# A change to a kernel

A Trainium2 kernel in raw Bass for eight cores. Each change is traced through the code before it is run; then its result is given, and at the end why.

## The inputs

From the reference program:

~~~python
kernel_name = 'mk_prb_d1_jaxref_1024_e9edbc'
def setup_inputs(seed: int = 0):
    np.random.seed(seed)
    _w = jnp.asarray
    def _L0_attn_setup():
        import jax, jax.numpy as jnp
        import numpy as np
        import math
        B, T, DIM = (4, 2048, 1024)
        N_HEADS, HEAD_DIM = (8, 128)
        WINDOW = 16
        EPS = 1e-06
        NEG = -1000000000.0
        def _alibi_slopes(n_heads):
            r = 2.0 ** (-8.0 / n_heads)
            return jnp.asarray([r ** i for i in range(n_heads)], dtype=jnp.float32)
        def _rms_norm(x, w, eps):
            var = jnp.mean(jnp.square(x), axis=-1, keepdims=True)
            return x * jax.lax.rsqrt(var + eps) * w
        key = jax.random.key(seed)
        ks = jax.random.split(key, 7)
        s = 1.0 / math.sqrt(DIM)
        return {'x': jax.random.normal(ks[0], (B, T, DIM), dtype=jnp.float32), 'wq': jax.random.normal(ks[1], (DIM, N_HEADS * HEAD_DIM), dtype=jnp.float32) * s, 'wk': jax.random.normal(ks[2], (DIM, N_HEADS * HEAD_DIM), dtype=jnp.float32) * s, 'wv': jax.random.normal(ks[3], (DIM, N_HEADS * HEAD_DIM), dtype=jnp.float32) * s, 'wo': jax.random.normal(ks[4], (N_HEADS * HEAD_DIM, DIM), dtype=jnp.float32) * s, 'q_norm_w': jnp.ones((N_HEADS * HEAD_DIM,), dtype=jnp.float32), 'k_norm_w': jnp.ones((N_HEADS * HEAD_DIM,), dtype=jnp.float32)}
    _L0_attn_in = _L0_attn_setup()
    def _L0_ffn_setup():
        import jax, jax.numpy as jnp
        import numpy as np
        B, S, H, F, E = (8, 2048, 1024, 4096, 8)
        INIT_LAMBDA = 0.2
        key = jax.random.key(seed)
        ks = jax.random.split(key, 12)
        std = 0.02
        return {'hidden_states': jax.random.normal(ks[0], (B, S, H), jnp.float32), 'gate_w1': jax.random.normal(ks[1], (H, H), jnp.float32) * 0.01, 'gate_b1': jnp.zeros((H,), jnp.float32), 'gate_w2': jax.random.normal(ks[2], (E, H), jnp.float32) * 0.01, 'gate_b2': jnp.full((E,), INIT_LAMBDA, jnp.float32), 'W1': jax.random.normal(ks[3], (F, H), jnp.float32) * std, 'b1': jax.random.normal(ks[4], (F,), jnp.float32) * std, 'W2': jax.random.normal(ks[5], (H, F), jnp.float32) * std, 'b2': jax.random.normal(ks[6], (H,), jnp.float32) * std, 'TW1': jax.random.normal(ks[7], (E, F, H), jnp.float32) * std, 'Tb1': jax.random.normal(ks[8], (E, F), jnp.float32) * std, 'TW2': jax.random.normal(ks[9], (E, H, F), jnp.float32) * std, 'Tb2': jax.random.normal(ks[10], (E, H), jnp.float32) * std}
    _L0_ffn_in = _L0_ffn_setup()
    _d = {
        "L0_attn_x": _L0_attn_in["x"],
        "L0_attn_wq": _L0_attn_in["wq"],
        "L0_attn_wk": _L0_attn_in["wk"],
        "L0_attn_wv": _L0_attn_in["wv"],
        "L0_attn_wo": _L0_attn_in["wo"],
        "L0_attn_q_norm_w": _L0_attn_in["q_norm_w"],
        "L0_attn_k_norm_w": _L0_attn_in["k_norm_w"],
        "L0_ffn_gate_w1": _L0_ffn_in["gate_w1"],
        "L0_ffn_gate_b1": _L0_ffn_in["gate_b1"],
        "L0_ffn_gate_w2": _L0_ffn_in["gate_w2"],
        "L0_ffn_gate_b2": _L0_ffn_in["gate_b2"],
        "L0_ffn_W1": _L0_ffn_in["W1"],
        "L0_ffn_b1": _L0_ffn_in["b1"],
        "L0_ffn_W2": _L0_ffn_in["W2"],
        "L0_ffn_b2": _L0_ffn_in["b2"],
        "L0_ffn_TW1": _L0_ffn_in["TW1"],
        "L0_ffn_Tb1": _L0_ffn_in["Tb1"],
        "L0_ffn_TW2": _L0_ffn_in["TW2"],
        "L0_ffn_Tb2": _L0_ffn_in["Tb2"],
    }
    _x0 = _d["L0_attn_x"]
    _d["L0_attn_x"] = jax.random.normal(jax.random.fold_in(jax.random.key(seed), 1), (4, 4096, 1024), dtype=_x0.dtype)
    del _x0
    return _d
~~~

## The kernel

This version passes the check below. Parts that the changes do not touch are left out, as marked.

~~~python
import math
import numpy as np
import ml_dtypes
from contextlib import ExitStack
import concourse.bass as bass
import concourse.mybir as mybir
from concourse.bass_utils import run_bass_kernel_spmd
F32 = mybir.dt.float32
BF16 = mybir.dt.bfloat16
AF = mybir.ActivationFunctionType
ALU = mybir.AluOpType
AX = mybir.AxisListType
BF = ml_dtypes.bfloat16
B, T, D = 4, 4096, 1024
OWN = 2048
NH, HD = 8, 128
FF = 4096
E = 8
NEG = -1e9
HALO = 16
XC = OWN + HALO
QB = 112
NB = 19
NU = 2 * NB
NX = 33
C_QW, C_KW, C_GB1, C_GW2, C_GB2, C_B1, C_TB1, C_B2, C_TB2, C_EPS = 0, 8, 16, 24, 88, 96, 128, 384, 392, 456
NCF = 460
B_ID, B_ONE, B_AL, B_AL0 = 0, 128, 256, 1280
NCB = 2304
S_ST, S_MV, S_LN, S_RS, S_HS, S_HB, S_PR, S_GR, S_G, S_MB1, S_MB2, S_NM, S_Z, S_RZ = (
    0, 72, 84, 90, 96, 160, 168, 232, 240, 248, 280, 288, 304, 320)
NSM = 336
def block_rows(b):
    return QB if b < NB - 1 else OWN - QB * (NB - 1)
def build_program():
    nc = bass.Bass("TRN2", target_bir_lowering=False, dynamic_dma_scratch_size=2048)
    def din(name, shape, dtype=F32):
        return nc.dram_tensor(name, list(shape), dtype, kind="ExternalInput").ap()
    x_d = din("x", (T, D))
    xh_d = din("xh", (HALO, D))
    xt_d = din("xt", (D, OWN))
    gw_d = din("gw", (8, 128, D))
    wq_d = din("wq", (8, 128, D))
    wk_d = din("wk", (8, 128, D))
    wv_d = din("wv", (2, 128, 4096))
    wo_d = din("wo", (8, 128, D))
    s1_d = din("s1", (16, 9, 128, 2048))
# ... lines 48 to 51 left out
    out_d = nc.dram_tensor("out", [D, OWN], F32, kind="ExternalOutput").ap()
    stack = ExitStack()
    def sb(name, cols, dtype=BF16):
        return stack.enter_context(nc.sbuf_tensor(name, [128, cols], dtype))[:]
    cf = sb("cf_s", NCF, F32)
    onesf = sb("onesf_s", 128, F32)
    cb = sb("cb_s", NCB)
    sm = sb("small", NSM, F32)
    XN = sb("xn", 8 * XC)
    A = [sb("baseA", 4096), sb("baseB", 4096)]
    R = [sb("ring0", 4096), sb("ring1", 4096), sb("ring2", 4096)]
    WQ = sb("wq_s", 8192)
    WK = sb("wk_s", 8192)
    WV = sb("wv_s", 8192)
    QY = sb("qy", 8 * OWN)
    KH = sb("kh", 8 * XC)
    GM = sb("gm", 10240)
    T1 = sb("tmp1", 4096)
    psb = [stack.enter_context(nc.psum_tensor("ps%d" % i, [128, 512], F32))[:] for i in range(8)]
    ps4 = [None, None]
    ident = cb[:, B_ID:B_ID + 128]
    ones = cb[:, B_ONE:B_ONE + 128]
    xn3 = XN.rearrange("p (k t) -> p k t", t=XC)
    qy3 = QY.rearrange("p (h t) -> p h t", t=OWN)
    kh3 = KH.rearrange("p (h t) -> p h t", t=XC)
# ... lines 77 to 85 left out
    OFF_RING = {3: 5, 4: 3, 5: 4, 6: 6, 7: 7, 8: 8, 12: 5, 13: 3, 14: 4, 15: 6, 19: 5, 20: 3, 21: 4,
                25: 9, 26: 10, 30: 9, 31: 10, 35: 9, 36: 10, 40: 9, 41: 10,
                48: 11, 49: 12, 53: 11, 54: 12, 58: 11, 59: 12, 63: 11, 67: 11, 71: 11, 75: 11}
    ON_RING = [n for n in range(128) if n not in OFF_RING]
    SLOT1 = [OFF_RING[n] if n in OFF_RING else (ON_RING.index(n) - len(ON_RING)) % 3 for n in range(128)]
    def before1(n):
        held = [k for k in range(n) if SLOT1[k] == SLOT1[n]]
        return held[-1] if held else None
    def turn1(n):
        return SLOT1[:n + 1].count(SLOT1[n])
    def block1(n):
        return slots1[SLOT1[n]]
# ... lines 98 to 112 left out
    FIVE = 80
    def slot2(n):
        return n % 4 if n < FIVE else (n - FIVE + 4) % 5
    SLOT2 = [slot2(n) for n in range(256)]
    def before2(n):
        held = [k for k in range(n) if SLOT2[k] == SLOT2[n]]
        return held[-1] if held else None
    def turn2(n):
        return SLOT2[:n + 1].count(SLOT2[n])
    wo = [WQ[:, 6144:7168], WQ[:, 7168:8192]]
    sq = [T1[:, i * 512:(i + 1) * 512] for i in range(2)]
    sqh = T1[:, 1024:1152]
    rl = T1[:, 1280:1312].bitcast(F32)
    rbh = T1[:, 1312:1344].bitcast(F32)
    rb = [T1[:, 1536:2560].bitcast(F32), T1[:, 2560:3584].bitcast(F32)]
    vt = [WQ[:, i * 512:(i + 1) * 512] for i in range(4)]
    pr = [WQ[:, 2048 + i * 512: 2048 + (i + 1) * 512] for i in range(4)]
    pt = [WQ[:, 4096 + i * 448: 4096 + (i + 1) * 448] for i in range(3)]
    names = (["d_x%d" % i for i in range(6)] + ["d_gw%d" % i for i in range(8)]
             + ["d_cf", "d_id", "d_cb", "d_wq", "d_wk", "d_wv", "d_base0", "d_base1"]
             + ["d_blk%d" % i for i in range(13)]
             + ["d_b20", "d_b21"] + ["d_s2%d" % i for i in range(5)]
             + ["d_xr%d" % i for i in range(4)] + ["d_st%d" % i for i in range(4)] + ["d_wo0", "d_wo1"]
             + ["v_st", "v_ag", "v_xn", "v_hb", "v_pr", "v_gr", "v_g", "v_mb", "v_merge", "v_kh", "v_khs",
                "v_scale", "v_max", "v_rz", "v_prob", "v_ptc", "v_out",
                "a_ln", "a_rs", "a_tr", "a_relu", "a_proj", "a_sq", "a_sqh", "a_lnh", "a_rbh", "a_ln1", "a_rb",
                "a_vt", "a_exp", "a_y", "a_gelu",
                "t_tr", "t_gate", "t_g", "t_proj", "t_kh", "t_ssqh", "t_ssq", "t_v", "t_s", "t_pt", "t_y",
                "t_f1", "t_f2", "t_fin"])
    S = {n: stack.enter_context(nc.semaphore(n)) for n in names}
    def c(i, n=1):
        return cf[:, i:i + n]
    def s(i, n=1):
        return sm[:, i:i + n]
    def gate_cols(ch):
        return xn3[:, :, HALO + 512 * ch: HALO + 512 * (ch + 1)] if ch < 4 else xo[ch % 2]
    def x_rows(i):
        return 128 if i < 32 else HALO
    LN_ORDER = list(range(16)) + [32] + list(range(16, 32))
    AFTER = {t: k for k, t in enumerate(LN_ORDER)}
    GW_FIRST = {8: 5}
    def load_block1(q, n):
        p, e = n // 8, n % 8
        if e == 0 and p >= 2:
            q.wait_ge(S["v_merge"], 8 * (p - 1))
            q.dma_start(out=base1[p % 2], in_=s1_d[p, 0]).then_inc(S["d_base%d" % (p % 2)], 16)
        if 3 <= n < 6:
            q.wait_ge(S["v_xn"], (30, 32, 33)[n - 3])
        if n in (25, 26):
            q.wait_ge(S["t_proj"], 32)
        if n in (48, 49):
            q.wait_ge(S["t_ssq"], 8)
        if n == 6:
            q.wait_ge(S["t_tr"], NX)
        if before1(n) is not None:
            q.wait_ge(S["v_merge"], before1(n) + 1)
        q.dma_start(out=block1(n), in_=s1_d[p, 1 + e]).then_inc(S["d_blk%d" % SLOT1[n]], 16)
    def sync_prog(q):
        q.dma_start(out=cb[:, 0:256], in_=cb_d[:, 0:256]).then_inc(S["d_id"], 16)
        for k, t in enumerate(LN_ORDER):
            if k == 1:
                q.dma_start(out=cf, in_=cf_d).then_inc(S["d_cf"], 16)
            if k in GW_FIRST:
                q.wait_ge(S["d_gw%d" % GW_FIRST[k]], 16)
            if k >= 6:
                q.wait_ge(S["v_xn"], k - 5)
            src = x_d[t * 128:(t + 1) * 128, :] if t < 32 else xh_d
            q.dma_start(out=xs[k % 6][0:x_rows(t), :], in_=src).then_inc(S["d_x%d" % (k % 6)], 16)
# ... lines 181 to 191 left out
        for g in range(32):
            if g < 2:
                q.wait_ge(S["v_merge"], 120)
            else:
                q.wait_ge(S["v_merge"], 128 + 8 * (g - 1))
            q.dma_start(out=base2[g % 2], in_=s2_d[g, 0]).then_inc(S["d_b2%d" % (g % 2)], 16)
            for e in range(8):
                n = 8 * g + e
                if n < 2:
                    q.wait_ge(S["v_merge"], 126)
                elif n < 4:
                    q.wait_ge(S["v_merge"], 128)
                elif n == FIVE:
                    q.wait_ge(S["t_f1"], 28)
                else:
                    q.wait_ge(S["v_merge"], 128 + before2(n) + 1)
                q.dma_start(out=ring2[SLOT2[n]], in_=s2_d[g, 1 + e]).then_inc(S["d_s2%d" % SLOT2[n]], 16)
    def gpsimd_prog(q):
        q.wait_ge(S["d_x2"], 16)
        for o in range(8):
            q.dma_start(out=gw[:, o * 1024:(o + 1) * 1024], in_=gw_d[o]).then_inc(S["d_gw%d" % o], 16)
        for h in range(8):
            q.wait_ge(S["v_xn"], 6 + h)
            q.dma_start(out=WQ[:, h * 1024:(h + 1) * 1024], in_=wq_d[h]).then_inc(S["d_wq"], 16)
        for h in range(8):
            q.wait_ge(S["v_xn"], 15 + h)
            q.dma_start(out=WK[:, h * 1024:(h + 1) * 1024], in_=wk_d[h]).then_inc(S["d_wk"], 16)
        for hf in range(2):
            for k in range(4):
                q.wait_ge(S["v_xn"], 25 + 4 * hf + k)
                q.dma_start(out=WV[:, hf * 4096 + k * 1024: hf * 4096 + (k + 1) * 1024],
                            in_=wv_d[hf][:, k * 1024:(k + 1) * 1024]).then_inc(S["d_wv"], 16)
        for ht in range(8):
            if ht < 2:
# ... lines 226 to 229 left out
    def merge1(v, n):
        p, e = n // 8, n % 8
        if e == 0:
            v.wait_ge(S["d_base%d" % (p % 2)], 16 * (p // 2 + 1))
        v.wait_ge(S["d_blk%d" % SLOT1[n]], 16 * turn1(n))
        if n == 0:
            v.wait_ge(S["v_g"], 1)
        else:
            v.wait_ge(S["v_merge"], n)
        dst = base1[p % 2]
        if e == 7:
            dst = m1[p]
            if p == 5:
                v.wait_ge(S["t_ssq"], 8)
            if p == 11:
                v.wait_ge(S["t_v"], NU)
            if p == 12:
                v.wait_ge(S["t_y"], NU)
        v.scalar_tensor_tensor(dst, block1(n), s(S_G + e), base1[p % 2],
                               op0=ALU.mult, op1=ALU.add).then_inc(S["v_merge"], 1)
    def merge2(v, n):
        g, e = n // 8, n % 8
        if e == 0:
            v.wait_ge(S["d_b2%d" % (g % 2)], 16 * (g // 2 + 1))
        v.wait_ge(S["d_s2%d" % SLOT2[n]], 16 * turn2(n))
        v.wait_ge(S["v_merge"], 128 + n)
        dst = base2[g % 2]
        if e == 7:
            dst = m2[g % NM2]
            if g in (4, 5):
                v.wait_ge(S["t_s"], NU)
            if g in (6, 7):
                v.wait_ge(S["t_f1"], 24)
            if g >= NM2:
                v.wait_ge(S["t_f2"], g - NM2 + 1)
        v.scalar_tensor_tensor(dst, ring2[SLOT2[n]], s(S_G + e), base2[g % 2],
                               op0=ALU.mult, op1=ALU.add).then_inc(S["v_merge"], 1)
    def ln_stats(v, k):
        t = LN_ORDER[k]
        rows, j = x_rows(t), k % 6
        v.wait_ge(S["d_x%d" % j], 16 * (k // 6 + 1))
        src = xs[j]
        for hf in range(2):
            v.bn_stats(sm[0:rows, S_ST + j * 12 + hf * 6: S_ST + j * 12 + (hf + 1) * 6],
                       src[0:rows, hf * 512:(hf + 1) * 512]).then_inc(S["v_st"], 1)
        v.wait_ge(S["v_st"], 2 * (k + 1))
        v.bn_aggr(sm[0:rows, S_MV + 2 * j: S_MV + 2 * j + 2],
                  sm[0:rows, S_ST + j * 12: S_ST + (j + 1) * 12]).then_inc(S["v_ag"], 1)
    def ln_norm(v, k):
        t = LN_ORDER[k]
        rows, j = x_rows(t), k % 6
        v.wait_ge(S["a_rs"], k + 1)
        if k >= 4:
            v.wait_ge(S["t_tr"], k - 3)
        v.tensor_scalar(xnb[k % 4][0:rows, :], xs[j][0:rows, :], sm[0:rows, S_MV + 2 * j: S_MV + 2 * j + 1],
                        sm[0:rows, S_RS + j: S_RS + j + 1],
                        op0=ALU.subtract, op1=ALU.mult).then_inc(S["v_xn"], 1)
    def scale_rows(v, r):
        is_k, ch = r // 4, r % 4
        v.wait_ge(S["a_rb"], r + 1)
        for hf in range(2):
            if is_k:
                dst = kh3[:, 4 * hf:4 * hf + 4, HALO + 512 * ch: HALO + 512 * (ch + 1)]
            else:
                dst = qy3[:, 4 * hf:4 * hf + 4, 512 * ch: 512 * (ch + 1)]
            v.tensor_tensor(dst, dst, rb[r % 2].unsqueeze(1).to_broadcast([128, 4, 512]),
                            op=ALU.mult).then_inc(S["v_scale"], 1)
    OUT_AFTER = (8, 11, 14, 17, 21, 25, 29, 31)
    def merge_biases(v):
        v.tensor_copy(s(S_MB1, 32), c(C_B1, 32)).then_inc(S["v_mb"], 1)
        v.tensor_copy(s(S_MB2, 8), c(C_B2, 8)).then_inc(S["v_mb"], 1)
        for e in range(E):
            v.wait_ge(S["v_mb"], 2 * e + 1)
            v.scalar_tensor_tensor(s(S_MB1, 32), c(C_TB1 + 32 * e, 32), s(S_G + e), s(S_MB1, 32),
                                   op0=ALU.mult, op1=ALU.add).then_inc(S["v_mb"], 1)
            v.wait_ge(S["v_mb"], 2 * e + 2)
            v.scalar_tensor_tensor(s(S_MB2, 8), c(C_TB2 + 8 * e, 8), s(S_G + e), s(S_MB2, 8),
                                   op0=ALU.mult, op1=ALU.add).then_inc(S["v_mb"], 1)
    def vector_prog(v):
        v.wait_ge(S["d_cf"], 16)
        ln_stats(v, 0)
        for k in range(NX):
            if k + 1 < NX:
                ln_stats(v, k + 1)
            ln_norm(v, k)
        v.wait_ge(S["a_relu"], 64)
        v.tensor_reduce(s(S_HB, 8), s(S_HS, 64).rearrange("p (o c) -> p o c", c=8), AX.X, ALU.add).then_inc(S["v_hb"], 1)
        v.wait_ge(S["v_hb"], 1)
        v.tensor_tensor(s(S_PR, 64).rearrange("p (o e) -> p o e", e=8), c(C_GW2, 64).rearrange("p (o e) -> p o e", e=8),
                        s(S_HB, 8).unsqueeze(2).to_broadcast([128, 8, 8]), op=ALU.mult).then_inc(S["v_pr"], 1)
        v.wait_ge(S["t_g"], 1)
        v.tensor_reduce(s(S_GR, 8), psb[6][:, 0:64].rearrange("p (o e) -> p e o", e=8), AX.X, ALU.add).then_inc(S["v_gr"], 1)
        v.wait_ge(S["v_gr"], 1)
        v.scalar_tensor_tensor(s(S_G, 8), s(S_GR, 8), 1.0 / T, c(C_GB2, 8),
                               op0=ALU.mult, op1=ALU.add).then_inc(S["v_g"], 1)
        n = 0
        for r in range(8):
            for _ in range((8, 6, 6, 5, 5, 4, 4, 5)[r]):
                merge1(v, n)
                n += 1
            scale_rows(v, r)
            if r == 4:
                v.wait_ge(S["v_merge"], 22)
                v.wait_ge(S["a_sqh"], 1)
                v.tensor_tensor(kh3[:, :, 0:HALO], psb[6][:, 0:128].rearrange("p (h t) -> p h t", t=HALO),
                                c(C_KW, 8).unsqueeze(2).to_broadcast([128, 8, HALO]),
                                op=ALU.mult).then_inc(S["v_kh"], 1)
                v.wait_ge(S["a_rbh"], 1)
                v.wait_ge(S["v_kh"], 1)
                v.tensor_tensor(kh3[:, :, 0:HALO], kh3[:, :, 0:HALO],
                                rbh.unsqueeze(1).to_broadcast([128, 8, HALO]), op=ALU.mult).then_inc(S["v_khs"], 1)
            if r == 5:
                merge_biases(v)
        for i in range(NU + 2):
            if i < NU:
                b = i // 2
                nq = block_rows(b)
                nk = nq + HALO
                v.wait_ge(S["t_s"], i + 1)
                if i >= 4:
                    v.wait_ge(S["a_exp"], 4 * (i - 3))
                v.tensor_reduce(sm[0:nq, S_NM + 4 * (i % 4): S_NM + 4 * (i % 4) + 4],
                                psb[2 + i % 2].rearrange("p (h t) -> p h t", t=128)[0:nq, :, 0:nk],
                                AX.X, ALU.max, negate=True).then_inc(S["v_max"], 1)
                merge1(v, n)
                n += 1
# ... lines 356 to 358 left out
                v.wait_ge(S["a_exp"], 4 * (i + 1))
                v.reciprocal(rz, z).then_inc(S["v_rz"], 1)
                v.wait_ge(S["v_rz"], i + 1)
                v.tensor_tensor(pv, pv, rz.unsqueeze(2).to_broadcast([nq, 4, nk]),
                                op=ALU.mult).then_inc(S["v_prob"], 1)
            if i >= 2:
                j = i - 2
# ... lines 366 to 387 left out
    def ln_rstd(a, k):
        t = LN_ORDER[k]
        rows, j = x_rows(t), k % 6
        a.wait_ge(S["v_ag"], k + 1)
        a.activation(sm[0:rows, S_LN + j: S_LN + j + 1], sm[0:rows, S_MV + 2 * j + 1: S_MV + 2 * j + 2], AF.Ln,
                     bias=cf[0:rows, C_EPS:C_EPS + 1]).then_inc(S["a_ln"], 1)
        a.wait_ge(S["a_ln"], k + 1)
        a.activation(sm[0:rows, S_RS + j: S_RS + j + 1], sm[0:rows, S_LN + j: S_LN + j + 1], AF.Exp,
                     scale=-0.5).then_inc(S["a_rs"], 1)
    def turn(a, k):
        t = LN_ORDER[k]
        a.wait_ge(S["t_tr"], k + 1)
        bank = psb[k % 2].bitcast(BF16)
        if t == 32:
            dst, src = xn3[:, :, 0:HALO], bank[:, 0:128].rearrange("p (k t) -> p k t", t=HALO)
        else:
            src = bank.rearrange("p (k t) -> p k t", t=128)
            dst = gate_cols(t // 4)[:, :, (t % 4) * 128:(t % 4 + 1) * 128]
            if t >= 24:
                a.wait_ge(S["t_gate"], 8 * (t // 4 - 1))
        a.activation(dst, src, AF.Copy).then_inc(S["a_tr"], 1)
    def scalar_prog(a):
        a.preload_act_table_set("natural_log_exp_and_others")
# ... lines 411 to 417 left out
        for ch in range(8):
            for o in range(8):
# ... lines 420 to 427 left out
                k = 8 * ch + o
                a.wait_ge(S["t_gate"], k + 1)
                bank = psb[2 + k % 4]
                a.activation(bank, bank, AF.Relu, bias=c(C_GB1 + o),
                             accum_out=s(S_HS + o * 8 + ch)).then_inc(S["a_relu"], 1)
        k = 0
        for r in range(8):
            is_k, ch = r // 4, r % 4
            if r == 4:
                a.wait_ge(S["v_merge"], 22)
            for h in range(8):
                a.wait_ge(S["t_proj"], k + 1)
                bank = psb[k % 4]
                if is_k:
                    dst = kh3[:, h, HALO + 512 * ch: HALO + 512 * (ch + 1)]
                else:
                    dst = qy3[:, h, 512 * ch: 512 * (ch + 1)]
                a.activation(sq[k % 2], bank, AF.Square, scale=1.0 / 32.0).then_inc(S["a_sq"], 1)
                a.activation(dst, bank, AF.Copy, scale=c((C_KW if is_k else C_QW) + h)).then_inc(S["a_proj"], 1)
                k += 1
                if k == 34:
                    a.wait_ge(S["t_kh"], 1)
                    a.activation(sqh, psb[6][:, 0:128], AF.Square, scale=1.0 / 32.0).then_inc(S["a_sqh"], 1)
                if k == 37:
                    a.wait_ge(S["t_ssqh"], 1)
                    a.activation(rl, psb[7][:, 0:HALO], AF.Ln, bias=c(C_EPS + 1)).then_inc(S["a_lnh"], 1)
                    a.wait_ge(S["a_lnh"], 1)
                    a.activation(rbh, rl, AF.Exp, scale=-0.5).then_inc(S["a_rbh"], 1)
            a.wait_ge(S["t_ssq"], r + 1)
            sums = psb[4 + r % 2]
            a.activation(sums, sums, AF.Ln, bias=c(C_EPS + 1)).then_inc(S["a_ln1"], 1)
            a.wait_ge(S["a_ln1"], r + 1)
            if r >= 2:
                a.wait_ge(S["v_scale"], 2 * (r - 1))
            if is_k:
                a.activation(rb[r % 2], sums, AF.Exp, scale=-0.5).then_inc(S["a_rb"], 1)
            else:
                a.activation(rb[r % 2], sums, AF.Exp, scale=-0.5, bias=c(C_EPS + 2)).then_inc(S["a_rb"], 1)
        a.wait_ge(S["v_merge"], 42)
        for i in range(NU + 3):
            if i < NU:
                nq = block_rows(i // 2)
                nk = nq + HALO
                a.wait_ge(S["v_max"], i + 1)
                if i >= 4:
                    a.wait_ge(S["t_pt"], i - 3)
                for j in range(4):
                    a.activation(pr[i % 4][0:nq, j * 128: j * 128 + nk], psb[2 + i % 2][0:nq, j * 128: j * 128 + nk],
                                 AF.Exp, bias=sm[0:nq, S_NM + 4 * (i % 4) + j: S_NM + 4 * (i % 4) + j + 1],
                                 accum_out=sm[0:nq, S_Z + 4 * (i % 4) + j: S_Z + 4 * (i % 4) + j + 1]
                                 ).then_inc(S["a_exp"], 1)
                a.wait_ge(S["t_v"], i + 1)
                a.activation(vt[i % 4][0:nk, :], psb[i % 2][0:nk, :], AF.Copy).then_inc(S["a_vt"], 1)
            if i >= 3:
                j = i - 3
                b, hf = j // 2, j % 2
                nq = block_rows(b)
                a.wait_ge(S["t_y"], j + 1)
                a.activation(qy3[:, 4 * hf:4 * hf + 4, QB * b: QB * b + nq],
                             psb[6 + j % 2][:, 0:448].rearrange("p (h t) -> p h t", t=QB)[:, :, 0:nq],
                             AF.Copy).then_inc(S["a_y"], 1)
        a.preload_act_table(AF.Gelu_apprx_tanh)
        a.wait_ge(S["v_mb"], 18)
        for f in range(24):
            a.wait_ge(S["t_f1"], f + 1)
# ... lines 493 to 497 left out
        for ch in range(4):
# ... lines 499 to 502 left out
        def load_x(ht, ch):
            a.dma_start(out=xr[ch], in_=xt_d[ht * 128:(ht + 1) * 128, ch * 512:(ch + 1) * 512]
                        ).then_inc(S["d_xr%d" % ch], 16)
        for ch in range(4):
# ... lines 507 to 516 left out
        for ch in range(4):
            a.wait_ge(S["d_st%d" % ch], 16 * 8)
    def turn_tile(t_, k):
        t = LN_ORDER[k]
        rows = x_rows(t)
        t_.wait_ge(S["v_xn"], k + 1)
        if k >= 2:
            t_.wait_ge(S["a_tr"], k - 1)
        bank = psb[k % 2].bitcast(BF16)
        for kt in range(8):
            mm = t_.transpose(bank[:, kt * rows:(kt + 1) * rows], xnb[k % 4][0:rows, kt * 128:(kt + 1) * 128],
                              ident[0:rows, 0:rows])
        mm.then_inc(S["t_tr"], 1)
    def f1_weights(f):
        return m1[f // 2][:, (f % 2) * 1024:(f % 2 + 1) * 1024]
    def attn_values(t_, i):
        b, hf = i // 2, i % 2
        nq = block_rows(b)
        nk = nq + HALO
        if i >= 2:
            t_.wait_ge(S["a_vt"], i - 1)
        else:
            t_.wait_ge(S["a_proj"], 61 + i)
        for kt in range(8):
            mm = t_.matmul(psb[i % 2][0:nk, :], xn3[:, kt, QB * b: QB * b + nk],
                           WV[:, hf * 4096 + kt * 512: hf * 4096 + (kt + 1) * 512], start=(kt == 0), stop=(kt == 7))
        mm.then_inc(S["t_v"], 1)
        if i >= 2:
            t_.wait_ge(S["a_exp"], 4 * (i - 1))
        else:
            t_.wait_ge(S["a_proj"], 63 + i)
        t_.wait_ge(S["v_scale"], 8 + 2 * ((QB * b + nq - 1) // 512 + 1))
        al = (B_AL0 if b == 0 else B_AL) + hf * 512
        pS = psb[2 + i % 2]
        t_.matmul(pS[0:nq, :], ident[0:nq, 0:nq], cb[0:nq, al:al + 512], start=True, stop=False)
        for j in range(4):
            h = 4 * hf + j
            mm = t_.matmul(pS[0:nq, j * 128: j * 128 + nk], qy3[:, h, QB * b: QB * b + nq],
                           kh3[:, h, QB * b: QB * b + nk], start=False, stop=(j == 3))
        mm.then_inc(S["t_s"], 1)
    def attn_turn(t_, i):
        nq = block_rows(i // 2)
        nk = nq + HALO
        t_.wait_ge(S["v_prob"], i + 1)
        if i >= 2:
            t_.wait_ge(S["v_ptc"], i - 1)
        else:
            t_.wait_ge(S["a_rb"], 7 + i)
        bank = psb[4 + i % 2].bitcast(BF16)
        for j in range(4):
            mm = t_.transpose(bank[0:nk, j * QB: j * QB + nq], pr[i % 4][0:nq, j * 128: j * 128 + nk],
                              ident[0:nq, 0:nq])
        mm.then_inc(S["t_pt"], 1)
    def attn_apply(t_, i):
        nq = block_rows(i // 2)
        nk = nq + HALO
        t_.wait_ge(S["v_ptc"], i + 1)
        t_.wait_ge(S["a_vt"], i + 1)
        if i >= 2:
            t_.wait_ge(S["a_y"], i - 1)
        bank = psb[6 + i % 2]
        for j in range(4):
            mm = t_.matmul(bank[:, j * QB: j * QB + nq], vt[i % 4][0:nk, j * 128:(j + 1) * 128],
                           pt[i % 3][0:nk, j * QB: j * QB + nq], start=True, stop=True)
        mm.then_inc(S["t_y"], 1)
    def tensor_prog(t_):
        t_.wait_ge(S["d_id"], 16)
# ... lines 584 to 586 left out
        for ch in range(8):
            for o in range(8):
# ... lines 589 to 591 left out
                if o == 0:
                    t_.wait_ge(S["a_tr"], 4 * (ch + 1) + (ch >= 4))
                if k >= 4:
                    t_.wait_ge(S["a_relu"], k - 3)
                cols = gate_cols(ch)
                for kt in range(8):
                    mm = t_.matmul(psb[2 + k % 4], gw[:, o * 1024 + kt * 128: o * 1024 + (kt + 1) * 128],
                                   cols[:, kt, :], start=(kt == 0), stop=(kt == 7))
                mm.then_inc(S["t_gate"], 1)
                if o % 2 == 0:
                    for _ in range(2 if ch == 3 and o == 0 else 1):
                        if nt < NX:
                            turn_tile(t_, nt)
                            nt += 1
        t_.wait_ge(S["v_pr"], 1)
        t_.wait_ge(S["d_cf"], 32)
        t_.matmul(psb[6][:, 0:64], onesf, s(S_PR, 64), start=True, stop=True).then_inc(S["t_g"], 1)
        t_.wait_ge(S["a_tr"], NX)
        t_.wait_ge(S["a_relu"], 64)
        t_.wait_ge(S["d_wq"], 128)
        k = 0
        for r in range(8):
            is_k, ch = r // 4, r % 4
            wt = WK if is_k else WQ
            for h in range(8 + 1):
                if h < 8:
                    if k == 32:
                        t_.wait_ge(S["d_wk"], 128)
                    if k >= 4:
                        t_.wait_ge(S["a_proj"], k - 3)
                    for kt in range(8):
                        mm = t_.matmul(psb[k % 4], wt[:, h * 1024 + kt * 128: h * 1024 + (kt + 1) * 128],
                                       xn3[:, kt, HALO + 512 * ch: HALO + 512 * (ch + 1)],
                                       start=(kt == 0), stop=(kt == 7))
                    mm.then_inc(S["t_proj"], 1)
                    k += 1
                if h >= 1:
                    j = 8 * r + h - 1
                    t_.wait_ge(S["a_sq"], j + 1)
                    if h == 1 and r >= 2:
                        t_.wait_ge(S["a_rb"], r - 1)
                    mm = t_.matmul(psb[4 + r % 2], ones, sq[j % 2], start=(h == 1), stop=(h == 8))
                if k == 33 and h == 0:
                    t_.wait_ge(S["v_gr"], 1)
                    for hh in range(8):
                        for kt in range(8):
                            mm = t_.matmul(psb[6][:, hh * HALO:(hh + 1) * HALO],
                                           WK[:, hh * 1024 + kt * 128: hh * 1024 + (kt + 1) * 128],
                                           xn3[:, kt, 0:HALO], start=(kt == 0), stop=(kt == 7))
                    mm.then_inc(S["t_kh"], 1)
                if k == 36 and h == 3:
                    t_.wait_ge(S["a_sqh"], 1)
                    for hh in range(8):
                        mh = t_.matmul(psb[7][:, 0:HALO], ones, sqh[:, hh * HALO:(hh + 1) * HALO],
                                       start=(hh == 0), stop=(hh == 7))
                    mh.then_inc(S["t_ssqh"], 1)
            mm.then_inc(S["t_ssq"], 1)
        t_.wait_ge(S["d_wv"], 128)
        t_.wait_ge(S["d_cb"], 16)
        t_.wait_ge(S["v_khs"], 1)
        t_.wait_ge(S["a_rb"], 7)
        for i in range(NU + 3):
            if i < NU:
                attn_values(t_, i)
            if 2 <= i < NU + 2:
                attn_turn(t_, i - 2)
            if i >= 3:
                attn_apply(t_, i - 3)
        t_.wait_ge(S["v_ptc"], NU)
        t_.wait_ge(S["a_y"], NU)
        for f in range(24):
            t_.wait_ge(S["v_merge"], 8 * (f // 2 + 1))
            if f >= 2:
                t_.wait_ge(S["a_gelu"], 4 * (f - 1))
            w = f1_weights(f)
            for kt in range(8):
                for ch in range(4):
                    mm = t_.matmul(psb[4 * (f % 2) + ch], w[:, kt * 128:(kt + 1) * 128],
                                   xn3[:, kt, HALO + 512 * ch: HALO + 512 * (ch + 1)],
                                   start=(kt == 0), stop=(kt == 7))
            mm.then_inc(S["t_f1"], 1)
        for ch in range(4):
            for f in range(24, 32):
                j = f - 24
                if ch == 0:
                    t_.wait_ge(S["v_merge"], 8 * (f // 2 + 1))
                    t_.wait_ge(S["a_gelu"], 92 if j < 4 else 96)
                    if j < 4:
                        t_.wait_ge(S["a_gelu"], 92)
# ... lines 681 to 728 left out
_NC_CACHE = {}
def _mask(first):
    q = np.arange(QB)[:, None]
    k = np.arange(128)[None, :]
    rel = k - HALO - q
    bad = (rel > 0) | (rel < -16)
    if first:
        bad = bad | (k < HALO)
    m = np.zeros((128, NH * 128), dtype=np.float32)
    for h in range(NH):
        m[0:QB, h * 128:(h + 1) * 128] = np.where(bad, NEG, (0.5 ** h) * rel)
    return m
def kernel(**inputs):
# ... lines 742 to 744 left out
    def f(k):
        return np.asarray(inputs[k], dtype=np.float32)
    def tiles(w, n):
        kk, mm = w.shape
        w = w.reshape(kk // 128, 128, n, mm // n)
        return np.ascontiguousarray(w.transpose(2, 1, 0, 3)).reshape(n, 128, (kk // 128) * (mm // n))
    def cols(v_):
        return v_.reshape(-1, 128).T
# ... lines 753 to 775 left out
    cfv[:, C_EPS + 2] = -0.5 * math.log(HD)
    shared = {
        "gw": tiles(f("L0_ffn_gate_w1").T, 8),
        "wq": tiles(f("L0_attn_wq"), 8), "wk": tiles(f("L0_attn_wk"), 8),
        "wv": tiles(f("L0_attn_wv"), 2), "wo": tiles(f("L0_attn_wo"), 8),
        "s1": s1, "s2": s2, "cf": cfv, "onesf": np.ones((128, 128), dtype=np.float32),
    }
    in_maps = []
    for core in range(8):
# ... lines 785 to 800 left out
    for core in range(8):
# ... lines 802 to 805 left out
~~~

## The check

Each version is built for the chip and then run in the instruction-level simulator with its race detector on. The run must end, and the outputs must be finite and agree with the reference within bounds. A version can fail by a data race, a semaphore race, a deadlock, NaN or inf, wrong values, a read of memory that it has not written, or a refusal by the build. The simulator fills memory that was never written with NaN and refuses most reads of bytes that still belong to an earlier tile. The race detector takes semaphore waits and drains, with what follows from them, as order. Queue order serves between TensorE's matmuls and transposes, except in the row-tile case below; on another engine it does not order a compute instruction's write after an earlier compute instruction's read, whatever the distance. It also counts as data races, when nothing orders them, two engines on one PSUM bank and 32-partition quadrant, reads included; two matmuls from different row tiles of one tiling mode into one bank and quadrant; and two Pool instructions in which different Q7 cores both read or both write the same 16 partitions, the cores being counted from each operand's start partition. A wait on an engine's compute instruction covers its earlier compute instructions. Most reads of SBUF or PSUM bytes last written under another tensor's name are refused, padding included.

## Change 1, to the kernel above

~~~diff
--- before.py
+++ after.py
@@ -30,6 +30,7 @@
 S_ST, S_MV, S_LN, S_RS, S_HS, S_HB, S_PR, S_GR, S_G, S_MB1, S_MB2, S_NM, S_Z, S_RZ = (
     0, 72, 84, 90, 96, 160, 168, 232, 240, 248, 280, 288, 304, 320)
 NSM = 336
+S_CW, S_SS, S_SL, S_SR = S_ST, S_ST + 8, S_ST + 12, S_ST + 16
 def block_rows(b):
     return QB if b < NB - 1 else OWN - QB * (NB - 1)
 def build_program():
@@ -40,8 +41,8 @@
     xh_d = din("xh", (HALO, D))
     xt_d = din("xt", (D, OWN))
     gw_d = din("gw", (8, 128, D))
-    wq_d = din("wq", (8, 128, D))
-    wk_d = din("wk", (8, 128, D))
+    wq_d = din("wq", (2, 128, 4096))
+    wk_d = din("wk", (2, 128, 4096))
     wv_d = din("wv", (2, 128, 4096))
     wo_d = din("wo", (8, 128, D))
     s1_d = din("s1", (16, 9, 128, 2048))
@@ -67,8 +68,8 @@
     KH = sb("kh", 8 * XC)
     GM = sb("gm", 10240)
     T1 = sb("tmp1", 4096)
-    psb = [stack.enter_context(nc.psum_tensor("ps%d" % i, [128, 512], F32))[:] for i in range(8)]
-    ps4 = [None, None]
+    PS = stack.enter_context(nc.psum_tensor("ps", [128, 4096], F32))[:]
+    psb = [PS[:, 512 * i: 512 * (i + 1)] for i in range(8)]
     ident = cb[:, B_ID:B_ID + 128]
     ones = cb[:, B_ONE:B_ONE + 128]
     xn3 = XN.rearrange("p (k t) -> p k t", t=XC)
@@ -120,11 +121,23 @@
     def turn2(n):
         return SLOT2[:n + 1].count(SLOT2[n])
     wo = [WQ[:, 6144:7168], WQ[:, 7168:8192]]
-    sq = [T1[:, i * 512:(i + 1) * 512] for i in range(2)]
-    sqh = T1[:, 1024:1152]
-    rl = T1[:, 1280:1312].bitcast(F32)
-    rbh = T1[:, 1312:1344].bitcast(F32)
-    rb = [T1[:, 1536:2560].bitcast(F32), T1[:, 2560:3584].bitcast(F32)]
+    sqj = T1[:, 0:1024]
+    qn = [T1[:, 1024:2048], T1[:, 2048:3072]]
+    NT = 33
+    def tile_rows(i):
+        return HALO if i == 16 else 128
+    def tile_cols(i):
+        if i == 16:
+            return slice(0, HALO)
+        tt = i if i < 16 else i - 17
+        return slice(HALO + 128 * tt, HALO + 128 * (tt + 1))
+    def tile_psum(i):
+        return PS[0:tile_rows(i), 1024 * (i % 2): 1024 * (i % 2) + 1024]
+    def turned(i):
+        rows = tile_rows(i)
+        return psb[4 + i % 2].bitcast(BF16)[:, 0:8 * rows].rearrange("p (h t) -> p h t", t=rows)
+    def small_col(i, at):
+        return sm[0:tile_rows(i), at + i % 4: at + i % 4 + 1]
     vt = [WQ[:, i * 512:(i + 1) * 512] for i in range(4)]
     pr = [WQ[:, 2048 + i * 512: 2048 + (i + 1) * 512] for i in range(4)]
     pt = [WQ[:, 4096 + i * 448: 4096 + (i + 1) * 448] for i in range(3)]
@@ -133,11 +146,11 @@
              + ["d_blk%d" % i for i in range(13)]
              + ["d_b20", "d_b21"] + ["d_s2%d" % i for i in range(5)]
              + ["d_xr%d" % i for i in range(4)] + ["d_st%d" % i for i in range(4)] + ["d_wo0", "d_wo1"]
-             + ["v_st", "v_ag", "v_xn", "v_hb", "v_pr", "v_gr", "v_g", "v_mb", "v_merge", "v_kh", "v_khs",
-                "v_scale", "v_max", "v_rz", "v_prob", "v_ptc", "v_out",
-                "a_ln", "a_rs", "a_tr", "a_relu", "a_proj", "a_sq", "a_sqh", "a_lnh", "a_rbh", "a_ln1", "a_rb",
+             + ["v_st", "v_ag", "v_xn", "v_hb", "v_pr", "v_gr", "v_g", "v_mb", "v_merge", "v_cw", "v_kt",
+                "v_max", "v_rz", "v_prob", "v_ptc", "v_out",
+                "a_ln", "a_rs", "a_tr", "a_relu", "a_sq", "a_ln1", "a_rb", "a_qn", "a_ev",
                 "a_vt", "a_exp", "a_y", "a_gelu",
-                "t_tr", "t_gate", "t_g", "t_proj", "t_kh", "t_ssqh", "t_ssq", "t_v", "t_s", "t_pt", "t_y",
+                "t_tr", "t_gate", "t_g", "t_proj", "t_tq", "t_v", "t_s", "t_pt", "t_y",
                 "t_f1", "t_f2", "t_fin"])
     S = {n: stack.enter_context(nc.semaphore(n)) for n in names}
     def c(i, n=1):
@@ -159,9 +172,9 @@
         if 3 <= n < 6:
             q.wait_ge(S["v_xn"], (30, 32, 33)[n - 3])
         if n in (25, 26):
-            q.wait_ge(S["t_proj"], 32)
+            q.wait_ge(S["t_proj"], 16)
         if n in (48, 49):
-            q.wait_ge(S["t_ssq"], 8)
+            q.wait_ge(S["t_tq"], NT)
         if n == 6:
             q.wait_ge(S["t_tr"], NX)
         if before1(n) is not None:
@@ -212,10 +225,10 @@
             q.dma_start(out=gw[:, o * 1024:(o + 1) * 1024], in_=gw_d[o]).then_inc(S["d_gw%d" % o], 16)
         for h in range(8):
             q.wait_ge(S["v_xn"], 6 + h)
-            q.dma_start(out=WQ[:, h * 1024:(h + 1) * 1024], in_=wq_d[h]).then_inc(S["d_wq"], 16)
+            q.dma_start(out=WQ[:, h * 1024:(h + 1) * 1024], in_=wq_d[h // 4][:, (h % 4) * 1024:(h % 4 + 1) * 1024]).then_inc(S["d_wq"], 16)
         for h in range(8):
             q.wait_ge(S["v_xn"], 15 + h)
-            q.dma_start(out=WK[:, h * 1024:(h + 1) * 1024], in_=wk_d[h]).then_inc(S["d_wk"], 16)
+            q.dma_start(out=WK[:, h * 1024:(h + 1) * 1024], in_=wk_d[h // 4][:, (h % 4) * 1024:(h % 4 + 1) * 1024]).then_inc(S["d_wk"], 16)
         for hf in range(2):
             for k in range(4):
                 q.wait_ge(S["v_xn"], 25 + 4 * hf + k)
@@ -240,7 +253,7 @@
         if e == 7:
             dst = m1[p]
             if p == 5:
-                v.wait_ge(S["t_ssq"], 8)
+                v.wait_ge(S["t_proj"], NT)
             if p == 11:
                 v.wait_ge(S["t_v"], NU)
             if p == 12:
@@ -284,16 +297,11 @@
         v.tensor_scalar(xnb[k % 4][0:rows, :], xs[j][0:rows, :], sm[0:rows, S_MV + 2 * j: S_MV + 2 * j + 1],
                         sm[0:rows, S_RS + j: S_RS + j + 1],
                         op0=ALU.subtract, op1=ALU.mult).then_inc(S["v_xn"], 1)
-    def scale_rows(v, r):
-        is_k, ch = r // 4, r % 4
-        v.wait_ge(S["a_rb"], r + 1)
-        for hf in range(2):
-            if is_k:
-                dst = kh3[:, 4 * hf:4 * hf + 4, HALO + 512 * ch: HALO + 512 * (ch + 1)]
-            else:
-                dst = qy3[:, 4 * hf:4 * hf + 4, 512 * ch: 512 * (ch + 1)]
-            v.tensor_tensor(dst, dst, rb[r % 2].unsqueeze(1).to_broadcast([128, 4, 512]),
-                            op=ALU.mult).then_inc(S["v_scale"], 1)
+    def k_high(v, i):
+        v.wait_ge(S["t_tq"], i + 1)
+        v.tensor_tensor(kh3[:, 4:8, tile_cols(i)], turned(i)[:, 4:8, :],
+                        s(S_CW + 4, 4).unsqueeze(2).to_broadcast([128, 4, tile_rows(i)]),
+                        op=ALU.mult).then_inc(S["v_kt"], 1)
     OUT_AFTER = (8, 11, 14, 17, 21, 25, 29, 31)
     def merge_biases(v):
         v.tensor_copy(s(S_MB1, 32), c(C_B1, 32)).then_inc(S["v_mb"], 1)
@@ -322,23 +330,19 @@
         v.wait_ge(S["v_gr"], 1)
         v.scalar_tensor_tensor(s(S_G, 8), s(S_GR, 8), 1.0 / T, c(C_GB2, 8),
                                op0=ALU.mult, op1=ALU.add).then_inc(S["v_g"], 1)
+        v.tensor_tensor(s(S_CW, 8), c(C_QW, 8), c(C_KW, 8), op=ALU.mult).then_inc(S["v_cw"], 1)
         n = 0
-        for r in range(8):
-            for _ in range((8, 6, 6, 5, 5, 4, 4, 5)[r]):
+        for _ in range(25):
+            merge1(v, n)
+            n += 1
+        v.wait_ge(S["v_cw"], 1)
+        v.wait_ge(S["v_merge"], 22)
+        for i in range(16, NT):
+            k_high(v, i)
+            for _ in range(2 if i % 3 == 1 else 1):
                 merge1(v, n)
                 n += 1
-            scale_rows(v, r)
-            if r == 4:
-                v.wait_ge(S["v_merge"], 22)
-                v.wait_ge(S["a_sqh"], 1)
-                v.tensor_tensor(kh3[:, :, 0:HALO], psb[6][:, 0:128].rearrange("p (h t) -> p h t", t=HALO),
-                                c(C_KW, 8).unsqueeze(2).to_broadcast([128, 8, HALO]),
-                                op=ALU.mult).then_inc(S["v_kh"], 1)
-                v.wait_ge(S["a_rbh"], 1)
-                v.wait_ge(S["v_kh"], 1)
-                v.tensor_tensor(kh3[:, :, 0:HALO], kh3[:, :, 0:HALO],
-                                rbh.unsqueeze(1).to_broadcast([128, 8, HALO]), op=ALU.mult).then_inc(S["v_khs"], 1)
-            if r == 5:
+            if i == 18:
                 merge_biases(v)
         for i in range(NU + 2):
             if i < NU:
@@ -430,39 +434,37 @@
                 bank = psb[2 + k % 4]
                 a.activation(bank, bank, AF.Relu, bias=c(C_GB1 + o),
                              accum_out=s(S_HS + o * 8 + ch)).then_inc(S["a_relu"], 1)
-        k = 0
-        for r in range(8):
-            is_k, ch = r // 4, r % 4
-            if r == 4:
-                a.wait_ge(S["v_merge"], 22)
-            for h in range(8):
-                a.wait_ge(S["t_proj"], k + 1)
-                bank = psb[k % 4]
-                if is_k:
-                    dst = kh3[:, h, HALO + 512 * ch: HALO + 512 * (ch + 1)]
+        a.wait_ge(S["v_cw"], 1)
+        for i in range(NT + 1):
+            if i < NT:
+                a.wait_ge(S["t_proj"], i + 1)
+                a.activation(sqj[0:tile_rows(i), :], tile_psum(i), AF.Square, scale=1.0 / 32.0,
+                             accum_out=small_col(i, S_SS)).then_inc(S["a_sq"], 1)
+                a.wait_ge(S["a_sq"], i + 1)
+                a.activation(small_col(i, S_SL), small_col(i, S_SS), AF.Ln,
+                             bias=cf[0:tile_rows(i), C_EPS + 1:C_EPS + 2]).then_inc(S["a_ln1"], 1)
+                a.wait_ge(S["a_ln1"], i + 1)
+                if i < 16:
+                    a.activation(small_col(i, S_SR), small_col(i, S_SL), AF.Exp, scale=-0.5,
+                                 bias=cf[0:tile_rows(i), C_EPS + 2:C_EPS + 3]).then_inc(S["a_rb"], 1)
                 else:
-                    dst = qy3[:, h, 512 * ch: 512 * (ch + 1)]
-                a.activation(sq[k % 2], bank, AF.Square, scale=1.0 / 32.0).then_inc(S["a_sq"], 1)
-                a.activation(dst, bank, AF.Copy, scale=c((C_KW if is_k else C_QW) + h)).then_inc(S["a_proj"], 1)
-                k += 1
-                if k == 34:
-                    a.wait_ge(S["t_kh"], 1)
-                    a.activation(sqh, psb[6][:, 0:128], AF.Square, scale=1.0 / 32.0).then_inc(S["a_sqh"], 1)
-                if k == 37:
-                    a.wait_ge(S["t_ssqh"], 1)
-                    a.activation(rl, psb[7][:, 0:HALO], AF.Ln, bias=c(C_EPS + 1)).then_inc(S["a_lnh"], 1)
-                    a.wait_ge(S["a_lnh"], 1)
-                    a.activation(rbh, rl, AF.Exp, scale=-0.5).then_inc(S["a_rbh"], 1)
-            a.wait_ge(S["t_ssq"], r + 1)
-            sums = psb[4 + r % 2]
-            a.activation(sums, sums, AF.Ln, bias=c(C_EPS + 1)).then_inc(S["a_ln1"], 1)
-            a.wait_ge(S["a_ln1"], r + 1)
-            if r >= 2:
-                a.wait_ge(S["v_scale"], 2 * (r - 1))
-            if is_k:
-                a.activation(rb[r % 2], sums, AF.Exp, scale=-0.5).then_inc(S["a_rb"], 1)
-            else:
-                a.activation(rb[r % 2], sums, AF.Exp, scale=-0.5, bias=c(C_EPS + 2)).then_inc(S["a_rb"], 1)
+                    a.activation(small_col(i, S_SR), small_col(i, S_SL), AF.Exp, scale=-0.5).then_inc(S["a_rb"], 1)
+                a.wait_ge(S["a_rb"], i + 1)
+                if i >= 2:
+                    a.wait_ge(S["t_tq"], i - 1)
+                a.activation(qn[i % 2][0:tile_rows(i), :], tile_psum(i), AF.Copy,
+                             scale=small_col(i, S_SR)).then_inc(S["a_qn"], 1)
+            if i >= 1:
+                j = i - 1
+                a.wait_ge(S["t_tq"], j + 1)
+                if j < 16:
+                    a.activation(qy3[:, :, 128 * j:128 * (j + 1)], turned(j), AF.Copy).then_inc(S["a_ev"], 1)
+                else:
+                    if j == 16:
+                        a.wait_ge(S["v_merge"], 22)
+                    for h in range(4):
+                        act = a.activation(kh3[:, h, tile_cols(j)], turned(j)[:, h, :], AF.Copy, scale=s(S_CW + h))
+                    act.then_inc(S["a_ev"], 1)
         a.wait_ge(S["v_merge"], 42)
         for i in range(NU + 3):
             if i < NU:
@@ -536,7 +538,7 @@
         if i >= 2:
             t_.wait_ge(S["a_vt"], i - 1)
         else:
-            t_.wait_ge(S["a_proj"], 61 + i)
+            t_.wait_ge(S["a_qn"], NT)
         for kt in range(8):
             mm = t_.matmul(psb[i % 2][0:nk, :], xn3[:, kt, QB * b: QB * b + nk],
                            WV[:, hf * 4096 + kt * 512: hf * 4096 + (kt + 1) * 512], start=(kt == 0), stop=(kt == 7))
@@ -544,8 +546,10 @@
         if i >= 2:
             t_.wait_ge(S["a_exp"], 4 * (i - 1))
         else:
-            t_.wait_ge(S["a_proj"], 63 + i)
-        t_.wait_ge(S["v_scale"], 8 + 2 * ((QB * b + nq - 1) // 512 + 1))
+            t_.wait_ge(S["a_qn"], NT)
+        last = (QB * b + nq - 1) // 128
+        t_.wait_ge(S["a_ev"], 18 + last)
+        t_.wait_ge(S["v_kt"], 2 + last)
         al = (B_AL0 if b == 0 else B_AL) + hf * 512
         pS = psb[2 + i % 2]
         t_.matmul(pS[0:nq, :], ident[0:nq, 0:nq], cb[0:nq, al:al + 512], start=True, stop=False)
@@ -561,7 +565,8 @@
         if i >= 2:
             t_.wait_ge(S["v_ptc"], i - 1)
         else:
-            t_.wait_ge(S["a_rb"], 7 + i)
+            t_.wait_ge(S["a_ev"], NT)
+            t_.wait_ge(S["v_kt"], 17)
         bank = psb[4 + i % 2].bitcast(BF16)
         for j in range(4):
             mm = t_.transpose(bank[0:nk, j * QB: j * QB + nq], pr[i % 4][0:nq, j * 128: j * 128 + nk],
@@ -609,47 +614,34 @@
         t_.wait_ge(S["a_tr"], NX)
         t_.wait_ge(S["a_relu"], 64)
         t_.wait_ge(S["d_wq"], 128)
-        k = 0
-        for r in range(8):
-            is_k, ch = r // 4, r % 4
-            wt = WK if is_k else WQ
-            for h in range(8 + 1):
-                if h < 8:
-                    if k == 32:
-                        t_.wait_ge(S["d_wk"], 128)
-                    if k >= 4:
-                        t_.wait_ge(S["a_proj"], k - 3)
-                    for kt in range(8):
-                        mm = t_.matmul(psb[k % 4], wt[:, h * 1024 + kt * 128: h * 1024 + (kt + 1) * 128],
-                                       xn3[:, kt, HALO + 512 * ch: HALO + 512 * (ch + 1)],
+        for i in range(NT + 1):
+            if i < NT:
+                wt = WQ if i < 16 else WK
+                rows = tile_rows(i)
+                if i == 16:
+                    t_.wait_ge(S["d_wk"], 128)
+                if i >= 2:
+                    t_.wait_ge(S["a_qn"], i - 1)
+                for kt in range(8):
+                    for hf in range(2):
+                        mm = t_.matmul(psb[2 * (i % 2) + hf][0:rows, :], xn3[:, kt, tile_cols(i)],
+                                       wt[:, hf * 4096 + kt * 512: hf * 4096 + (kt + 1) * 512],
                                        start=(kt == 0), stop=(kt == 7))
-                    mm.then_inc(S["t_proj"], 1)
-                    k += 1
-                if h >= 1:
-                    j = 8 * r + h - 1
-                    t_.wait_ge(S["a_sq"], j + 1)
-                    if h == 1 and r >= 2:
-                        t_.wait_ge(S["a_rb"], r - 1)
-                    mm = t_.matmul(psb[4 + r % 2], ones, sq[j % 2], start=(h == 1), stop=(h == 8))
-                if k == 33 and h == 0:
-                    t_.wait_ge(S["v_gr"], 1)
-                    for hh in range(8):
-                        for kt in range(8):
-                            mm = t_.matmul(psb[6][:, hh * HALO:(hh + 1) * HALO],
-                                           WK[:, hh * 1024 + kt * 128: hh * 1024 + (kt + 1) * 128],
-                                           xn3[:, kt, 0:HALO], start=(kt == 0), stop=(kt == 7))
-                    mm.then_inc(S["t_kh"], 1)
-                if k == 36 and h == 3:
-                    t_.wait_ge(S["a_sqh"], 1)
-                    for hh in range(8):
-                        mh = t_.matmul(psb[7][:, 0:HALO], ones, sqh[:, hh * HALO:(hh + 1) * HALO],
-                                       start=(hh == 0), stop=(hh == 7))
-                    mh.then_inc(S["t_ssqh"], 1)
-            mm.then_inc(S["t_ssq"], 1)
+                mm.then_inc(S["t_proj"], 1)
+            if i >= 1:
+                j = i - 1
+                rows = tile_rows(j)
+                t_.wait_ge(S["a_qn"], j + 1)
+                if j >= 2:
+                    t_.wait_ge(S["a_ev"], j - 1)
+                if j >= 18:
+                    t_.wait_ge(S["v_kt"], j - 17)
+                for h in range(8):
+                    mm = t_.transpose(turned(j)[:, h, :], qn[j % 2][0:rows, h * 128:(h + 1) * 128],
+                                      ident[0:rows, 0:rows])
+                mm.then_inc(S["t_tq"], 1)
         t_.wait_ge(S["d_wv"], 128)
         t_.wait_ge(S["d_cb"], 16)
-        t_.wait_ge(S["v_khs"], 1)
-        t_.wait_ge(S["a_rb"], 7)
         for i in range(NU + 3):
             if i < NU:
                 attn_values(t_, i)
@@ -776,7 +768,7 @@
     cfv[:, C_EPS + 2] = -0.5 * math.log(HD)
     shared = {
         "gw": tiles(f("L0_ffn_gate_w1").T, 8),
-        "wq": tiles(f("L0_attn_wq"), 8), "wk": tiles(f("L0_attn_wk"), 8),
+        "wq": tiles(f("L0_attn_wq"), 2), "wk": tiles(f("L0_attn_wk"), 2),
         "wv": tiles(f("L0_attn_wv"), 2), "wo": tiles(f("L0_attn_wo"), 8),
         "s1": s1, "s2": s2, "cf": cfv, "onesf": np.ones((128, 128), dtype=np.float32),
     }
~~~

### Trace

1. Hunks in order.
- Constants: `S_CW, S_SS, S_SL, S_SR` reuse columns 0..19 of `sm`, formerly only the `S_ST` scratch.
- `wq_d`, `wk_d` become (2, 128, 4096).
- The eight PSUM tensors become one `PS` [128, 4096] F32 with `psb` as slices; `ps4` goes.
- T1: `sqj` 0:1024, `qn` 1024:3072; `sq`, `sqh`, `rl`, `rbh`, `rb` go. Helpers are added for 33 token tiles (16 Q, halo, 16 K).
- Semaphores: adds `v_cw`, `v_kt`, `a_qn`, `a_ev`, `t_tq`; drops `v_kh`, `v_khs`, `v_scale`, `a_proj`, `a_sqh`, `a_lnh`, `a_rbh`, `t_kh`, `t_ssqh`, `t_ssq`.
- Loads: blocks 25, 26 wait `t_proj` 16; blocks 48, 49 wait `t_tq` 33; WQ and WK pieces are re-indexed.
- `merge1` p == 5 waits `t_proj` 33.
- Vector: `scale_rows` becomes `k_high`; the merge schedule changes.
- Scalar: Square with accumulator, Ln, Exp, scaled Copy into `qn`, evacuation into QY and KH.
- Attention waits move to `a_qn`, `a_ev`, `v_kt`.
- Tensor: row-major projections in banks 0..3, transposes in banks 4, 5.
- Host: `tiles(..., 2)`.

2. Weight layout. `tiles(w, 2)` gives [hf, p, kt*512 + col]. The DMA for h = 5 reads `wq_d[1][:, 1024:2048]` into WQ 5120:6144, which equals hf*4096 + 1024. The matmul reads `hf * 4096 + kt * 512`. Output is [rows, 512], one bank, with K = 128. The stationary operand `xn3[:, kt, tile_cols(i)]` is [128, rows]. Tile 0 takes columns 16..143, tile 16 takes 0..15, tile 32 takes 1936..2063 (tt = 15). All inside XC = 2064. Layout agrees.

3. Do the small columns collide? `S_CW` is written after `v.wait_ge(S["v_gr"], 1)`, which covers every earlier bn_aggr read of columns 0..19. Scalar begins with `a.wait_ge(S["v_cw"], 1)`, so its writes come later still. `small_col` rotates by i % 4: SS is read by Ln before `a_ln1` is awaited, SL by Exp before `a_rb` is awaited. SR is read by the Copy counted in `a_qn`; Scalar's wait on `t_tq` for that tile follows TensorE's `a_qn` wait, before SR is reused at i + 4. Each is written before it is read, and the halo uses rows 0:16 throughout. `sqj` is rewritten only after `a_sq`. No conflict here.

4. PSUM form. `tile_psum(i)` spans two banks, 1024 fp32. The Trainium skill's advanced page says that one instruction may read several PSUM banks on trn2. `turned(i)` is 8*128 bf16 = 2048 bytes, one bank; the halo uses 8*16. Transposes from `qn` (bf16) write bf16. Each matmul output stays in a single bank, and `start=(kt == 0)` opens one group per bank. No unwritten byte is read: 8 transposes fill what the evacuations read.

5. Projection banks. i = 0 uses banks 0, 1, after `a_tr` NX and `a_relu` 64. i = 1 uses 2, 3. i = 2 returns to 0, 1 after `a_qn` 1, and that wait covers the Square of tile 0 as well. i = 32 waits `a_qn` 31, which covers tile 30. `qn[i % 2]` is rewritten after `t_tq` i - 1, the transpose of tile i - 2. Scalar and Tensor are ordered on banks 0..3.

6. Transpose banks for reuse. j = 18 writes bank 4 after `a_ev` 17 and `v_kt` 1, covering both halves of tile 16. j = 32 waits `a_ev` 31 and `v_kt` 15, covering tile 30. Tensor against each reader is ordered.

7. Are the two readers ordered against each other? From tile 16 on, bank 4 + j % 2 has two consumers. Scalar waits `a.wait_ge(S["t_tq"], j + 1)` and runs four copies with `turned(j)[:, h, :]` for h 0..3, PSUM inputs on all 128 partitions. Vector waits `v.wait_ge(S["t_tq"], i + 1)` and reads `turned(i)[:, 4:8, :]`, again 128 partitions. For tile 16 both read bank 4 on `t_tq` 17: Scalar bytes 0..127, Vector bytes 128..255 of the same 2 KiB bank, in all four quadrants.

8. Could another wait order tile 16's reads indirectly? Scalar's other wait there is `v_merge` 22, met by merges that precede `k_high(16)`. Its next waits on Tensor need `t_proj` and `t_tq` of later tiles, none of which comes before its copies of tile 16. Vector's waits before `k_high(16)` are `v_cw`, `v_merge` 22 and the block DMAs of merges 0..24; none follows `a_ev` 17. Scalar never waits `v_kt`, and Vector never waits `a_ev` in the printed loop. TensorE's joint wait on `a_ev` and `v_kt` comes afterwards, so it orders neither reader before the other.

9. Middle and last trips. Tile 24 (bank 4): both wait only `t_tq` 25 for it; TensorE rewrites bank 4 at j = 26 after both. Tile 32 (bank 4): both are released by `t_tq` 33. The pattern holds for all 17 tiles. The Trainium skill's PSUM page states that ScalarE and VectorE on one bank and quadrant collide, reads against reads and disjoint columns included. The check counts the same thing as a data race. Splitting the heads 0..3 and 4..7 does not separate banks, since 8 heads of bf16 fill exactly one.

10. Progress. Vector merges 0..24, then runs 17 trips with six doubles (i = 16, 19, 22, 25, 28, 31), 23 merges, reaching n = 48. Merge 25 needs `t_proj` 16, which depends on Scalar and Tensor Q tiles only. Merge 47 waits `t_proj` 33; tile 32 needs `a_qn` 31, which rests on `v_kt` counts that Vector has already passed. Block 48 waits `t_tq` 33, needing `v_kt` 15, met before. Merge 48 falls in attention. No cycle appears in the printed part; the merges past attention and part of the Sync queue are left out.

11. Attention entry. b = 0: last = 0, `a_ev` 18 covers Q tile 0, the halo and K tile 0; `v_kt` 2 covers halo and K tile 0. b = 18: last = 15, giving 33 and 17, the totals. Banks 0..3 wait `a_qn` 33, banks 4, 5 wait `a_ev` 33 and `v_kt` 17. Bank 6's earlier read by `v_gr` precedes `attn_apply` through `v_ptc`. These close.

12. Values. Q is scaled by its row's rsqrt with the log(HD) bias, K by its own; the weights are folded into K as `S_CW` = QW*KW per feature, right for the dot product. The `v_cw` wait precedes both uses.

13. Weighing. The only fault found is steps 7 to 9: two engines read one PSUM bank and quadrant with no order, on tile 16 first, for any schedule in which the detector judges by waits. Build legality, deadlock and values look sound in the printed lines; whether a left-out line still uses `ps4` cannot be seen. The forecast is a data race, a bank conflict between the Scalar copies and `k_high`.

Verdict before the run: it fails with a data race (chance of passing: 4 in 100).

### Result

The version failed with a data race.

~~~text
PsumBankConflict: PSUM bank conflict (core 0): Activation READ(ps) and the earlier DVE READ(ps) both use PSUM bank 4, partitions 0-31, and nothing orders them: the earlier instruction is DVE instruction #163 and engine Activation is only synchronized with DVE instructions through #159.
Prior Instruction I-6749 : DVE TensorTensor out=[dt.bfloat16@kh_set+8256:[[16512, 128], [2064, 4], [1, 16]]] in=[dt.bfloat16@ps_set+4160:[[8192, 128], [1, 64]], dt.float32@small_set+4:[[336, 128], [1, 4], [0, 16]]] op=AluOpType.mult  update:S[v_kt]++1
Current Instruction I-8970 : ACT Activation out=[dt.bfloat16@kh_set:[[16512, 128], [1, 16]]] in=[dt.bfloat16@ps_set+4096:[[8192, 128], [1, 16]], 0, dt.float32@small_set:[[336, 128], [1, 1]], 0] func=ActivationFunctionType.Copy 
~~~

## Why change 1 failed

Another version passed the same check. Against the failing version:

~~~diff
--- before.py
+++ after.py
@@ -133,9 +133,10 @@
         return slice(HALO + 128 * tt, HALO + 128 * (tt + 1))
     def tile_psum(i):
         return PS[0:tile_rows(i), 1024 * (i % 2): 1024 * (i % 2) + 1024]
-    def turned(i):
+    def turned(i, h0, nh):
         rows = tile_rows(i)
-        return psb[4 + i % 2].bitcast(BF16)[:, 0:8 * rows].rearrange("p (h t) -> p h t", t=rows)
+        bank = psb[(6 if i >= 16 and h0 >= 4 else 4) + i % 2].bitcast(BF16)
+        return bank[:, 0:8 * rows].rearrange("p (h t) -> p h t", t=rows)[:, h0:h0 + nh, :]
     def small_col(i, at):
         return sm[0:tile_rows(i), at + i % 4: at + i % 4 + 1]
     vt = [WQ[:, i * 512:(i + 1) * 512] for i in range(4)]
@@ -299,7 +300,7 @@
                         op0=ALU.subtract, op1=ALU.mult).then_inc(S["v_xn"], 1)
     def k_high(v, i):
         v.wait_ge(S["t_tq"], i + 1)
-        v.tensor_tensor(kh3[:, 4:8, tile_cols(i)], turned(i)[:, 4:8, :],
+        v.tensor_tensor(kh3[:, 4:8, tile_cols(i)], turned(i, 4, 4),
                         s(S_CW + 4, 4).unsqueeze(2).to_broadcast([128, 4, tile_rows(i)]),
                         op=ALU.mult).then_inc(S["v_kt"], 1)
     OUT_AFTER = (8, 11, 14, 17, 21, 25, 29, 31)
@@ -458,12 +459,12 @@
                 j = i - 1
                 a.wait_ge(S["t_tq"], j + 1)
                 if j < 16:
-                    a.activation(qy3[:, :, 128 * j:128 * (j + 1)], turned(j), AF.Copy).then_inc(S["a_ev"], 1)
+                    a.activation(qy3[:, :, 128 * j:128 * (j + 1)], turned(j, 0, 8), AF.Copy).then_inc(S["a_ev"], 1)
                 else:
                     if j == 16:
                         a.wait_ge(S["v_merge"], 22)
                     for h in range(4):
-                        act = a.activation(kh3[:, h, tile_cols(j)], turned(j)[:, h, :], AF.Copy, scale=s(S_CW + h))
+                        act = a.activation(kh3[:, h, tile_cols(j)], turned(j, h, 1)[:, 0, :], AF.Copy, scale=s(S_CW + h))
                     act.then_inc(S["a_ev"], 1)
         a.wait_ge(S["v_merge"], 42)
         for i in range(NU + 3):
@@ -637,7 +638,7 @@
                 if j >= 18:
                     t_.wait_ge(S["v_kt"], j - 17)
                 for h in range(8):
-                    mm = t_.transpose(turned(j)[:, h, :], qn[j % 2][0:rows, h * 128:(h + 1) * 128],
+                    mm = t_.transpose(turned(j, h, 1)[:, 0, :], qn[j % 2][0:rows, h * 128:(h + 1) * 128],
                                       ident[0:rows, 0:rows])
                 mm.then_inc(S["t_tq"], 1)
         t_.wait_ge(S["d_wv"], 128)
~~~

`k_high(v, 16)` and Scalar's copies for `j == 16` both wait for `t_tq` 17, then read bank 4: `psb[4 + i % 2]`. The message's Vector operand starts at bf16 element 4160, 64 past bank 4's start at 4096; Scalar's starts at 4096. The bytes are disjoint, but the bank and quadrant are the same.

Nothing orders the pair. Scalar's `v_merge` 22 reaches only Vector merge 21. Merges 22 to 24 follow, then `k_high`, which fits "synchronized ... through #159" against #163. Neither engine waits for the other's `a_ev` or `v_kt`; TensorE waits for both, but for this pair not until tile 18's transposes. The failing version repeats this on all 17 tiles from 16 to 32.

The deciding rule is the check's and the Trainium skill's PSUM page: two engines on one bank and quadrant collide, reads included.

The repair's `turned(i, h0, nh)` puts heads 4 to 7 of these tiles in bank 6 or 7, and all three users (Vector, Scalar, the transposes) take their slices from it. Scalar keeps bank 4 or 5. That cures the conflict. The fault matters on a chip too: by that page reads that overlap in time raise `PSUM_COLLISION` and mostly return wrong data (this kernel on a chip: not run).

The trace in hindsight. The forecast was right. Step 7 decided it, with step 8 excluding indirect order; the message names the same tile, bank and engines.

Step 8 is false in "none of which comes before its copies of tile 16": in trip i = 17 Scalar passes `t_proj` 18 before those copies. TensorE increments it before tile 16's transposes, so it follows no `v_kt`; the conclusion stands. Its list of Vector's waits is also incomplete: merges 0 to 24 wait for `v_g`, the base loads and earlier merges as well, none of which follows `a_ev` 17.

Step 9 is false for tile 16 in "8 heads of bf16 fill exactly one": there 8 * 16 * 2 = 256 bytes, an eighth of a bank; 128-row tiles do fill 2048.

Step 11's `v_ptc` order for bank 6 rests on a left-out increment. The passing version bears out, for this check, the trace on layout and small columns, and settles its doubts over `ps4` and progress.

To carry over. When one PSUM bank's evacuation is split between ScalarE and VectorE, check that each engine's share lies in its own bank (or quadrant), or that a wait orders the two readers; disjoint columns released by the same semaphore count still collide.
